# A change to a kernel

A Trainium2 kernel in raw Bass. Each change is traced through the code before it is run; then its result is given, and at the end why.

## The inputs

The reference program's inputs, by name, type and shape:

~~~text
x: float32 [2, 512, 128]
ctx_1024: float32 [2, 77, 128]
L0_xattn_in_proj_w: float32 [384, 128]
L0_xattn_in_proj_b: float32 [384]
L0_xattn_out_w: float32 [128, 128]
L0_xattn_out_b: float32 [128]
L0_xattn_score_w: float32 [1, 128]
L0_xattn_score_b: float32 [1]
L1_xattn_WQ1: float32 [128, 128]
L1_xattn_WK1: float32 [128, 128]
L1_xattn_WV1: float32 [128, 128]
L1_xattn_WQ2: float32 [128, 128]
L1_xattn_WK2: float32 [128, 128]
L1_xattn_WV2: float32 [128, 128]
L1_xattn_W_ff1: float32 [128, 512]
L1_xattn_b_ff1: float32 [512]
L1_xattn_W_ff2: float32 [512, 128]
L1_xattn_b_ff2: float32 [128]
L1_xattn_g1: float32 [128]
L1_xattn_be1: float32 [128]
L1_xattn_g2: float32 [128]
L1_xattn_be2: float32 [128]
L1_xattn_g3: float32 [128]
L1_xattn_be3: float32 [128]
L2_xattn_ln1_g: float32 [128]
L2_xattn_ln1_b: float32 [128]
L2_xattn_sa_wq: float32 [128, 128]
L2_xattn_sa_bq: float32 [128]
L2_xattn_sa_wk: float32 [128, 128]
L2_xattn_sa_bk: float32 [128]
L2_xattn_sa_wv: float32 [128, 128]
L2_xattn_sa_bv: float32 [128]
L2_xattn_sa_wo: float32 [128, 128]
L2_xattn_sa_bo: float32 [128]
L2_xattn_ln2_g: float32 [128]
L2_xattn_ln2_b: float32 [128]
L2_xattn_ca_wq: float32 [128, 128]
L2_xattn_ca_bq: float32 [128]
L2_xattn_ca_wk: float32 [128, 128]
L2_xattn_ca_bk: float32 [128]
L2_xattn_ca_wv: float32 [128, 128]
L2_xattn_ca_bv: float32 [128]
L2_xattn_ca_wo: float32 [128, 128]
L2_xattn_ca_bo: float32 [128]
L2_xattn_ln3_g: float32 [128]
L2_xattn_ln3_b: float32 [128]
L2_xattn_fc1_w: float32 [128, 512]
L2_xattn_fc1_b: float32 [512]
L2_xattn_fc2_w: float32 [512, 128]
L2_xattn_fc2_b: float32 [128]
L3_xattn_ln1_g: float32 [128]
L3_xattn_ln1_b: float32 [128]
L3_xattn_ln2_g: float32 [128]
L3_xattn_ln2_b: float32 [128]
L3_xattn_ln3_g: float32 [128]
L3_xattn_ln3_b: float32 [128]
L3_xattn_a1_wq: float32 [128, 128]
L3_xattn_a1_wk: float32 [128, 128]
L3_xattn_a1_wv: float32 [128, 128]
L3_xattn_a1_wo: float32 [128, 128]
L3_xattn_a1_bo: float32 [128]
L3_xattn_a2_wq: float32 [128, 128]
L3_xattn_a2_wk: float32 [128, 128]
L3_xattn_a2_wv: float32 [128, 128]
L3_xattn_a2_wo: float32 [128, 128]
L3_xattn_a2_bo: float32 [128]
L3_xattn_ff_w1: float32 [128, 1024]
L3_xattn_ff_b1: float32 [1024]
L3_xattn_ff_w2: float32 [512, 128]
L3_xattn_ff_b2: float32 [128]
L3_xattn_d_q1: float32 [1]
L3_xattn_d_k1: float32 [1]
L3_xattn_d_v1: float32 [1]
L3_xattn_d_w1: float32 [1]
L3_xattn_d_q2: float32 [1]
L3_xattn_d_k2: float32 [1]
L3_xattn_d_v2: float32 [1]
L3_xattn_d_w2: float32 [1]
~~~

## The kernel

This version passes the check below. Parts that the changes do not touch are left out, as marked.

~~~python
from contextlib import ExitStack
import numpy as np
import concourse.bass as bass
from concourse import mybir
F32 = mybir.dt.float32
BF16 = mybir.dt.bfloat16
F16 = mybir.dt.float16
I16 = mybir.dt.int16
ALU = mybir.AluOpType
ACT = mybir.ActivationFunctionType
AX = mybir.AxisListType.X
P = 128
D = 128
B, N, M = 2, 512, 77
H = 16
DH = D // H
QB = N // P
T = B * QB
NT = B * N
U = B * H
TOPK = 10
# ... lines 22 to 49 left out
DQ1, DK1, DV1, DW1, DQ2, DK2, DV2, DW2, SCORE_B = range(9)
# ... lines 51 to 85 left out
def build(nc, ins, out, stop=99):
    ctx = ExitStack()
    with ctx:
        def sb(name, shape, dt=F32):
            return ctx.enter_context(nc.sbuf_tensor(name, shape, dt))
# ... lines 91 to 110 left out
        def S(name):
            name = shared.get(name, (name, 0))[0]
            if name not in sems:
                sems[name] = ctx.enter_context(nc.semaphore(name.replace(".", "_")))
            return sems[name]
        rope_dram = nc.inline_tensor(rope_tables(), name="rope_tables").ap()
        x = sb("x", [P, T, D])
        ctx_rows = sb("ctx_rows", [M, B, D])
        col_rows = sb("col_rows", [NCOL, P])
        cols = sb("cols", [P, NCOL])
        rows = sb("rows", [1, len(ROWS), D])
        spread = sb("spread", [P, len(SPREAD), D])
        scalar_row = sb("scalar_row", [1, 9])
        scalars = sb("scalars", [P, 9])
        in_proj = sb("in_proj", [P, 4, D])
        wT = sb("wT", [P, 4, D])
        wsq = sb("wsq", [P, len(SQUARE), D])
        W = {n: wsq[:, i, :] for i, n in enumerate(SQUARE)}
        l1_w1, l1_w2 = sb("l1_w1", [P, FF]), sb("l1_w2", [P, FC, D])
        l2_w1, l2_w2 = sb("l2_w1", [P, FF]), sb("l2_w2", [P, FC, D])
        l3_w1, l3_w2 = sb("l3_w1", [P, 2 * FF]), sb("l3_w2", [P, FC, D])
        cos_t, sin_t = sb("cos_t", [P, N]), sb("sin_t", [P, N])
        ident, ident16 = sb("ident", [P, P]), sb("ident16", [P, P], BF16)
        swap = sb("swap", [P, P])
        hide_q = sb("hide_q", [P, P], BF16)
        band_mask = sb("band_mask", [P, V])
# ... lines 137 to 142 stand in the diff
        e_buf = sb("e_buf", [P, 2, 2048])
        t_buf = sb("t_buf", [P, 2, 2048], BF16)
        pt_buf = sb("pt_buf", [P, 2, 512])
        xT = sb("xT", [P, NT])
        xh = sb("xh", [P, T, D])
        ctxT = sb("ctxT", [P, B * M])
        qT, kT = sb("qT", [P, NT]), sb("kT", [P, NT])
        ta, tb = sb("ta", [P, NT]), sb("tb", [P, NT])
        v_rows = sb("v_rows", [P, T, D])
# ... lines 152 to 157 left out
        vc = sb("vc", [M, 4, B, D])
        vc3 = sb("vc3", [M, B, D], BF16)
# ... lines 160 to 166 left out
        sders = sb("sders", [P, 16])
# ... lines 168 to 175 left out
        onehotT = gel[0:TOPK, :, :].rearrange("r b (t n) -> r b t n", n=P)
        kept = sb("kept", [P, T])
# ... lines 178 to 180 left out
        l0_p = e_buf[0:80, 1, 512:512 + 4 * M].rearrange("p (n m) -> p n m", m=M)
        l0_st = sb("l0_st", [80, 3, 4])
# ... lines 183 to 185 left out
        l0_ao = sb("l0_ao", [TOPK, B, D])
# ... lines 187 to 204 left out
        ps = ctx.enter_context(nc.psum_tensor("ps", [P, 8, 512], F32))
# ... lines 206 to 210 left out
        def row(name):
            return rows[0:1, ROWS.index(name), :]
        def sc(k):
            return scalars[:, k:k + 1]
        def half(a, i):
            return a[:, i * N:(i + 1) * N]
        def half_rows(a, i):
            return a[:, i * QB:(i + 1) * QB, :]
        def turned(n):
            return S(f"L3.turned{n % TURNING}"), 16 * (n // TURNING + 1)
        def bank_rows(k):
            return ps[:, k, :].rearrange("p (t d) -> p t d", d=D)
        x_dram = ins["x"].rearrange("b (t p) d -> p (b t) d", p=P)
        out_dram = out.rearrange("b (t p) d -> p (b t) d", p=P)
        ln_index = {}
        for layer in ("L1", "L2", "L3"):
            for k in range(3):
                ln_index[f"{layer}.ln{k + 1}"] = len(ln_index)
        turns = ["L1.sa", "L1.ca", "L1.ff", "L2.sa", "L2.ca0", "L2.ca", "L2.co", "L2.ff",
                 "L3.sa", "L3.ca0", "L3.ca", "L3.co", "L3.ff"]
# ... lines 231 to 237 stand in the diff
            return pair, g // V, g % V, qb
        final, final_each = {0: ("L0.x", QB), 1: ("L1.ln3.x", 1), 2: ("L2.ff.x", 1)}.get(stop, ("L3.ff.x", 1))
        block = ctx.enter_context(nc.Block())
        @block.sync
        def _(sp):
# ... lines 243 to 246 left out
            sp.dma_start(ctx_rows[:, :, :], ins["ctx_1024"].rearrange("b m d -> m b d")).then_inc(S("ctx.loaded"), 16)
# ... lines 248 to 254 left out
            sp.dma_start(cos_t[:, :], rope_dram[0]).then_inc(S("rope.loaded"), 16)
            sp.dma_start(sin_t[:, :], rope_dram[1]).then_inc(S("rope.loaded"), 16)
# ... lines 257 to 263 left out
            sp.wait_ge(S("L3.vflat.base"), 1)
            sp.wait_ge(S("ctx.quant"), 2)
# ... lines 266 to 268 left out
            if stop >= 3:
# ... lines 270 to 276 left out
                for i in range(T):
                    done, value = turned(PAIRS + i)
                    sp.wait_ge(S("cross.rounded"), i + 1)
                    if i >= len(flat_turned):
                        sp.wait_ge(S("cross.keys"), i - len(flat_turned) + 1)
# ... lines 282 to 288 left out
        def _(pool):
            def select(m, pattern, base, mult, fill, op, src=None):
                return pool.affine_select(out=m, in_=m if src is None else src, compare_op=op, fill=fill, base=base,
                                          pattern=pattern, channel_multiplier=mult)
            pool.memset(ident[:, :], 0.0).then_inc(S("const.base"), 1)
            pool.memset(ident16[:, :], 0.0).then_inc(S("const.base"), 1)
            pool.memset(no_weight[:, :], 0.0).then_inc(S("const.base"), 1)
# ... lines 296 to 305 stand in the diff
            select(head_mask[:, :], [[-DH, H]], 0, 1, 0.0, ALU.is_ge).then_inc(S("const.made"), 1)
            pool.wait_ge(S("const.made"), 4)
            select(head_mask[:, :], [[DH, H]], DH - 1, -1, 0.0, ALU.is_ge).then_inc(S("const.made"), 1)
            sw, idn = (a[:, :].rearrange("p (h s d) -> p h s d", s=2, d=DH // 2) for a in (swap, ident))
            pool.tensor_copy(sw[:, :, 0, :], idn[:, :, 1, :]).then_inc(S("const.made"), 1)
            pool.tensor_copy(sw[:, :, 1, :], idn[:, :, 0, :]).then_inc(S("const.made"), 1)
            pool.memset(neg_max[:, :], 0.0).then_inc(S("heads.base"), 1)
            pool.memset(vc2[:, :, :, DH:DH + 1], 1.0).then_inc(S("heads.base"), 1)
            pool.memset(v_one[:, :, :, :, DH:DH + 1], 1.0).then_inc(S("heads.base"), 1)
            def masked_keys(dst, src, b):
                pool.tensor_tensor(dst[:, b, :, :], src[:, b * M:(b + 1) * M].unsqueeze(1).broadcast_to([P, H, M]),
                                   head_mask[:, :].unsqueeze(2).broadcast_to([P, H, M]), ALU.mult
# ... lines 318 to 323 stand in the diff
                pool.tensor_scalar(km2[:, :, v, :], kc2, band_mask[:, v:v + 1], 0.0, ALU.mult, ALU.add
                                   ).then_inc(S("ctx.masked"), 1)
                pool.tensor_scalar(k12[:, :, v, :], kc2, band_mask[:, v:v + 1], band_one[:, v:v + 1],
                                   ALU.mult, ALU.add).then_inc(S("ctx.masked"), 1)
            pool.wait_ge(S("ctx.quant"), 2)
            for b in range(B):
                masked_keys(km3, kc[:, 3, :], b)
            pool.memset(v_flat[:, :, :, :], 0.0).then_inc(S("L3.vflat.base"), 1)
            def rstds(name):
                for k in range(B):
                    r = rstd[:, k * QB:(k + 1) * QB]
                    pool.wait_ge(S("ln.mv"), B * ln_index[name] + k + 1)
                    pool.tensor_scalar(r, mv[:, k * QB:(k + 1) * QB, 1], EPS, None, ALU.add).then_inc(S("ln.ve"), 1)
                    pool.wait_ge(S("ln.ve"), B * ln_index[name] + k + 1)
                    pool.tensor_tensor(r, r, minus_half[:, :], ALU.pow).then_inc(S("ln.rstd"), 1)
            def post_norm(name, g, be):
                for k in range(B):
                    pool.wait_ge(S(f"{name}.scaled"), count(name, "scaled") + k + 1)
                    pool.tensor_tensor(half_rows(x, k), half_rows(xh, k),
                                       spread[:, be, :].unsqueeze(1).broadcast_to([P, QB, D]), ALU.add
                                       ).then_inc(S(f"{name}.x"), 1)
            def add_bias(name, free, each=1):
                for k in range(B):
                    pool.wait_ge(S(free), count(*free.rsplit(".", 1)) + each * (k + 1))
                    bias = spread[:, SPREAD.index(BIAS[name]), :].unsqueeze(1).broadcast_to([P, QB, D])
                    pool.tensor_tensor(half_rows(x, k), half_rows(x, k), bias, ALU.add).then_inc(S("add.biased"), 1)
            pool.wait_ge(S("spread.loaded"), 16)
            for k in range(3):
                if stop >= 1:
                    if k == 2:
                        for h in range(B):
                            pool.wait_ge(S("state.turned"), state("L1.ff", h))
                            bias = spread[:, SPREAD.index(BIAS["L1.ff"]), :].unsqueeze(1).broadcast_to([P, QB, D])
                            pool.tensor_tensor(half_rows(x, h), half_rows(x, h), bias, ALU.add
                                               ).then_inc(S("add.biased"), 1)
                    rstds(f"L1.ln{k + 1}")
                    post_norm(f"L1.ln{k + 1}", 2 * k, 2 * k + 1)
            def diagonals():
                for b in range(B):
                    for v in range(V):
                        for kb in range(QB):
# ... lines 365 to 369 left out
            def shift_pairs():
                def shift(n):
                    c = 2 * (n % 8)
                    pool.wait_ge(S("ints.nm"), n + 1)
                    pool.tensor_scalar(stats[:, 1, c:c + 2], stats[:, 0, c:c + 2], sders[:, 8:9], None, ALU.mult
                                       ).then_inc(S("ints.m"), 1)
                def rounded(n):
                    pool.wait_ge(S("ints.recip"), n // 2 + 1)
                    if n >= TURNING:
                        pool.wait_ge(*turned(n - TURNING))
                    for j in range(2):
                        c = 2 * (n % 8) + j
                        pool.tensor_scalar(t_rows[n % TURNING][:, j, :], e_ring[n % len(e_ring)][:, j, :],
                                          stats[:, 2, c:c + 1], 0.0, ALU.mult, ALU.add).then_inc(S("ints.rounded"), 1)
# ... lines 384 to 394 left out
            for layer in ("L2", "L3"):
                for k in range(3):
                    if stop >= int(layer[1]):
# ... lines 398 to 401 left out
                        if layer == "L2" and k == 1 and stop >= 3:
                            pool.wait_ge(S("heads.pv"), count("L2.sa", "pv") + 4 * T)
                            pool.memset(v_band[:, :, :, :, :], 0.0).then_inc(S("L3.v.base"), 1)
# ... lines 405 to 409 left out
        def _(pe):
            def turn_state(name, src, ready, each=1):
                for k in range(B):
                    pe.wait_ge(S(ready), count(*ready.rsplit(".", 1)) + each * (k + 1))
                    for t in range(QB):
                        mm = pe.transpose(ps[:, k, t * P:(t + 1) * P], src[:, k * QB + t, :], ident[:, :])
                    mm.then_inc(S("state.turned"), 1)
            def project(name, w, k, bank):
                return pe.matmul(ps[:, bank, :], w, half(xT, k), start=True, stop=True)
            def qkv(name, wq, wk, wv):
                for k in range(B):
                    pe.wait_ge(S("state.T"), state(name, k))
                    project(name, wq, k, 2 + k).then_inc(S(f"{name}.q.mm"), 1)
                    project(name, wk, k, 4 + k).then_inc(S(f"{name}.k.mm"), 1)
                    for t in range(QB):
# ... lines 425 to 431 stand in the diff
                    n = width(i)
                    mm = pe.matmul(ps[:, 2 + i % 2, 0:n], tile(qT, i), keys(i), start=True, stop=not causal)
                    if causal:
                        mm = pe.matmul(ps[:, 2 + i % 2, n - P:n], ident16[:, :], hide_q[:, :], start=False, stop=True)
                    mm.then_inc(S("one.s"), 1)
                def turn(i):
                    pe.wait_ge(S("one.exp"), count(name, "exp") + i + 1)
                    if i >= 2:
                        pe.wait_ge(S("one.pt"), count(name, "pt") + i - 1)
                    n = width(i)
                    for c in range(0, n, P):
                        w = min(P, n - c)
                        mm = pe.transpose(ps[0:w, 4 + i % 2, c:c + P], e_buf[:, i % 2, c:c + w], ident[:, :])
                    mm.then_inc(S("one.t"), 1)
                def outputs(i):
                    pe.wait_ge(S("one.pt"), count(name, "pt") + i + 1)
                    if i >= 2:
                        pe.wait_ge(S("one.x"), count(name, "x") + i - 1)
                    n = width(i)
                    for c in range(0, n, P):
                        w = min(P, n - c)
                        mm = pe.matmul(ps[:, 6 + i % 2, 0:P], pt_buf[0:w, i % 2, c:c + P], values(i, c // P),
                                       start=(c == 0), stop=(c + P >= n))
                    mm.then_inc(S("one.o"), 1)
                pe.wait_ge(S(q_ready), q_count)
# ... lines 457 to 462 stand in the diff
                        outputs(i - 2)
            def feed_forward(name, w1, w2, gated=False):
                pe.wait_ge(S("ffw.loaded"), 96)
                for k in range(B):
                    pe.wait_ge(S("state.T"), state(name, k))
                    for c in range(FC):
                        n = k * FC + c
                        if gated:
                            if n >= 2:
                                pe.wait_ge(S("ff.hid"), count(name, "hid") + n - 1)
                            pe.matmul(ps[:, HIDDEN[2 * (n % 2)], :], tile(w1, c), half(xT, k), start=True, stop=True)
                            mm = pe.matmul(ps[:, HIDDEN[2 * (n % 2) + 1], :], tile(w1, FC + c), half(xT, k),
                                           start=True, stop=True)
                        else:
                            if n >= 4:
                                pe.wait_ge(S("ff.hid"), count(name, "hid") + n - 3)
                            mm = pe.matmul(ps[:, HIDDEN[n % 4], :], tile(w1, c), half(xT, k), start=True, stop=True)
                        mm.then_inc(S("ff.h"), 1)
                for k in range(B):
                    pe.wait_ge(S("ff.hid"), count(name, "hid") + FC * (k + 1))
# ... lines 483 to 487 left out
                    mm.then_inc(S("add.o"), 1)
# ... lines 489 to 491 left out
            def project_rows(name, wo):
                for k in range(B):
                    pe.wait_ge(S("state.T"), state(name, k))
# ... lines 495 to 562 left out
            def cross():
                def scores(i):
                    if i >= 2:
                        pe.wait_ge(S("cross.sub"), i - 1)
# ... lines 567 to 570 left out
                def outputs(i):
                    b, t = divmod(i, QB)
                    pe.wait_ge(S("cross.keys"), i + 1)
# ... lines 574 to 585 left out
            pe.wait_ge(S("const.made"), 7)
            pe.wait_ge(S("x.loaded"), 16)
            for k in range(B):
                for t in range(QB):
                    mm = pe.transpose(ps[:, k, t * P:(t + 1) * P], x[:, k * QB + t, :], ident[:, :])
                mm.then_inc(S("L0.turned"), 1)
            pe.wait_ge(S("cols.loaded"), 16)
            pe.transpose(ps[:, 2, 0:NCOL], col_rows[:, :], ident[0:NCOL, 0:NCOL]).then_inc(S("cols.turned"), 1)
            pe.wait_ge(S("scalars.loaded"), 16)
            pe.matmul(ps[:, 2, 64:73], ones_row[:, :], scalar_row[:, :], start=True, stop=True
                      ).then_inc(S("cols.turned"), 1)
            pe.wait_ge(S("ctx.loaded"), 16)
            for b in range(B):
                mm = pe.transpose(ps[:, 2, 128 + b * M:128 + (b + 1) * M], ctx_rows[:, b, :], ident[0:M, 0:M])
            mm.then_inc(S("cols.turned"), 1)
# ... lines 601 to 603 left out
            mm.then_inc(S("wT.turned"), 1)
            pe.wait_ge(S("L0.z3"), 1)
            pe.wait_ge(S("L0.xT"), B)
# ... lines 607 to 616 left out
            for layer, (wk, wv, bv) in enumerate(ctx_w):
# ... lines 618 to 624 left out
                mm.then_inc(S("ctx.mm"), 1)
            pe.wait_ge(S("ctx.k"), 3)
            pe.matmul(ps[:, 1, 0:B * M], swap[:, :], kc[:, 2, :], start=True, stop=True).then_inc(S("ctx.swapped"), 1)
# ... lines 628 to 632 left out
            for b in range(B):
                for t in range(QB):
                    mm = pe.matmul(ps[:, 3, b * TOPK:(b + 1) * TOPK], x[:, b * QB + t, :], onehot[:, b, t, :],
                                   start=(t == 0), stop=(t == QB - 1))
            mm.then_inc(S("L0.picked"), 1)
            for b in range(B):
                if b == 0:
                    pe.wait_ge(S("ctx.k"), 4)
                    pe.wait_ge(S("ctx.v"), 4)
                for t in range(QB):
                    mm = pe.transpose(ps[0:TOPK, 5 + b, t * P:(t + 1) * P], onehot[:, b, t, :], ident[:, :])
            mm.then_inc(S("L0.onehotT.mm"), 1)
# ... lines 645 to 650 stand in the diff
                    mm = pe.matmul(ps[0:80, 7, (2 * b + c) * M:(2 * b + c + 1) * M],
                                   l0_qblk[:, b, c * 80:(c + 1) * 80], kc[:, 0, b * M:(b + 1) * M],
                                   start=True, stop=True)
            mm.then_inc(S("L0.s"), 1)
            pe.wait_ge(S("L0.p"), 1)
            for n in range(4):
                mm = pe.transpose(ps[0:M, 3, n * 80:(n + 1) * 80], l0_p[:, n, :], ident[0:80, 0:80])
            mm.then_inc(S("L0.t"), 1)
            pe.wait_ge(S("L0.pt"), 1)
            for b in range(B):
                mm = pe.matmul(ps[:, 4, b * 160:(b + 1) * 160], vc[:, 0, b, :], l0_pt[:, b * 160:(b + 1) * 160],
                               start=True, stop=True)
            mm.then_inc(S("L0.oT.mm"), 1)
            pe.wait_ge(S("L0.oT"), 1)
            for b in range(B):
                o = ps[0:TOPK, 7, b * D:(b + 1) * D]
                pe.matmul(o, l0_ot[:, b, :], wT[:, 3, :], start=True, stop=False)
# ... lines 668 to 685 stand in the diff
                    project("L1.ca", W["L1_xattn_WQ2"], k, 2 + k).then_inc(S("L1.ca.q.mm"), 1)
                single_attention("L1.ca", "L1.ca.q", B, lambda i: kc[:, 1, (i // QB) * M:(i // QB + 1) * M],
                                 lambda i: M, lambda i, c: vc[:, 1, i // QB, :], False)
                turn_state("L1.ff", x, "L1.ln2.x")
                feed_forward("L1.ff", l1_w1, l1_w2)
            if stop >= 2:
                turn_state("L2.sa", xh, "L2.ln1.xh")
                qkv("L2.sa", W["L2_xattn_sa_wq"], W["L2_xattn_sa_wk"], W["L2_xattn_sa_wv"])
                for n, src in enumerate((qT, kT)):
                    for k in range(B):
                        pe.wait_ge(S("L2.sa.qk"), 2 * n + k + 1)
                        pe.matmul(ps[:, 2 * n + k, :], swap[:, :], half(src, k), start=True, stop=True
                                  ).then_inc(S("L2.sa.swapped"), 1)
                pe.wait_ge(S("L2.sa.v"), B)
                pe.wait_ge(S("L2.sa.rope"), 2 * B)
                for b in range(B):
                    for v in range(V):
                        pe.wait_ge(S("L2.sa.keys"), v + 1)
# ... lines 704 to 713 left out
                for k in range(B):
                    pe.wait_ge(S("state.T"), state("L2.ca", k))
# ... lines 716 to 720 left out
                pe.wait_ge(S("ctx.masked"), 2 * V + B)
# ... lines 722 to 730 left out
            if stop >= 3:
# ... lines 732 to 734 left out
                def int_scores(n):
                    pair, b, v, qb = pair_of(n)
                    if n >= 3:
                        pe.wait_ge(S("ints.exp"), 2 * (n - 2))
# ... lines 739 to 743 left out
                def int_outputs(n):
                    pair, b, v, qb = pair_of(n)
                    pe.wait_ge(S("ints.pt"), n + 1)
                    if n == PAIRS // B:
                        pe.wait_ge(S("state.T"), state("L3.ca0", 0))
# ... lines 749 to 768 left out
                for k in range(B):
                    pe.wait_ge(S("state.T"), state("L3.ca", k))
# ... lines 771 to 776 left out
        def _(act):
            def copy(o, i, sem):
                act.activation(o, i, ACT.Copy).then_inc(S(sem), 1)
            def state_out(name, g=None, b=None):
                for k in range(B):
                    act.wait_ge(S("state.turned"), turnings(name, k))
                    if g is None:
                        copy(half(xT, k), ps[:, k, :], "state.T")
                    else:
                        act.activation(half(xT, k), ps[:, k, :], ACT.Identity, scale=g, bias=b
                                       ).then_inc(S("state.T"), 1)
            def project_out(dst, mm, bank, sem, bias=None):
                for k in range(B):
                    act.wait_ge(S(mm), k + 1)
                    if bias is None:
                        copy(half(dst, k), ps[:, bank + k, :], sem)
                    else:
                        act.activation(half(dst, k), ps[:, bank + k, :], ACT.Identity, bias=bias).then_inc(S(sem), 1)
            def single_attention(name, width):
                for i in range(T + 1):
                    if i < T:
                        act.wait_ge(S("one.m"), count(name, "m") + i + 1)
                        if i >= 2:
                            act.wait_ge(S("one.t"), count(name, "t") + i - 1)
                        act.activation(e_buf[:, i % 2, 0:width(i)], ps[:, 2 + i % 2, 0:width(i)], ACT.Exp,
                                       bias=stats[:, 1, i:i + 1], scale=ONE_SCALE, accum_out=stats[:, 2, i:i + 1]
                                       ).then_inc(S("one.exp"), 1)
                    if i >= 1:
                        j = i - 1
                        act.wait_ge(S("one.t"), count(name, "t") + j + 1)
                        if j >= 2:
                            act.wait_ge(S("one.o"), count(name, "o") + j - 1)
                        r, n = min(P, width(j)), max(P, width(j))
                        copy(pt_buf[0:r, j % 2, 0:n], ps[0:r, 4 + j % 2, 0:n], "one.pt")
            def hidden(name, func, bias):
                for n in range(B * FC):
                    k, c = divmod(n, FC)
                    act.wait_ge(S("ff.h"), count(name, "h") + n + 1)
                    act.activation(half(hid[:, c, :], k), ps[:, HIDDEN[n % 4], :], func, bias=col(bias, c)
                                   ).then_inc(S("ff.hid"), 1)
# ... lines 817 to 825 left out
            def cross():
                def rounded(i):
                    act.wait_ge(S("cross.scaled"), i + 1)
                    if i >= len(flat_rows):
                        act.wait_ge(*turned(PAIRS + i - len(flat_rows)))
                    act.activation(flat_rows[i % len(flat_rows)][:, 0:FLAT], flat_e[i % len(flat_e)], ACT.Identity
                                   ).then_inc(S("cross.rounded"), 1)
                for i in range(T + FLAT_ROUND_BEHIND):
                    if i < T:
                        act.wait_ge(S("cross.sub"), i + 1)
                        e = flat_e[i % len(flat_e)]
                        act.activation(e, e, ACT.Exp, scale=sders[:, 9:10]).then_inc(S("cross.exp"), 1)
                    if i >= FLAT_ROUND_BEHIND:
                        rounded(i - FLAT_ROUND_BEHIND)
                for b in range(B):
                    act.wait_ge(S("cross.pv"), QB * (b + 1))
                    act.activation(half(xT, b), ps[:, 6 + b, :], ACT.Identity, scale=sders[:, 11:12]
                                   ).then_inc(S("state.T"), 1)
            for k in range(B):
                act.wait_ge(S("L0.turned"), k + 1)
                copy(half(xT, k), ps[:, k, :], "L0.xT")
            act.wait_ge(S("wT.turned"), 1)
            copy(wT[:, :, :].rearrange("p t d -> p (t d)"), ps[:, 3, :], "wT.made")
            act.wait_ge(S("cols.made"), 1)
            for layer, bias in enumerate((col("L0_xattn_in_proj_b", 1), None, col("L2_xattn_ca_bk"), None)):
                act.wait_ge(S("ctx.mm"), layer + 1)
                src = ps[:, (5, 6, 7, 0)[layer], 0:B * M]
                if bias is None:
                    copy(kc[:, layer, :], src, "ctx.k")
                else:
                    act.activation(kc[:, layer, :], src, ACT.Identity, bias=bias).then_inc(S("ctx.k"), 1)
            act.wait_ge(S("L0.picked"), 1)
            copy(l0_xs[:, :], ps[:, 3, 0:B * TOPK], "L0.picked.sb")
            act.wait_ge(S("L0.sub"), 1)
            act.activation(l0_p, l0_p, ACT.Exp, scale=HEAD_SCALE).then_inc(S("L0.exp"), 1)
            act.wait_ge(S("L0.t"), 1)
            copy(l0_pt, ps[0:M, 3, 0:B * 160], "L0.pt")
# ... lines 863 to 869 stand in the diff
                state_out("L1.ca")
                project_out(qT, "L1.ca.q.mm", 2, "L1.ca.q")
                single_attention("L1.ca", lambda i: M)
                state_out("L1.ff")
                hidden("L1.ff", ACT.Relu, "L1_xattn_b_ff1")
            if stop >= 2:
                state_out("L2.sa", col("L2_xattn_ln1_g"), col("L2_xattn_ln1_b"))
                project_out(qT, "L2.sa.q.mm", 2, "L2.sa.qk", col("L2_xattn_sa_bq"))
                project_out(kT, "L2.sa.k.mm", 4, "L2.sa.qk", col("L2_xattn_sa_bk"))
                act.wait_ge(S("L2.sa.rope"), 2 * B)
# ... lines 880 to 883 left out
                state_out("L2.ca0")
                state_out("L2.ca", col("L2_xattn_ln2_g"), col("L2_xattn_ln2_b"))
# ... lines 886 to 890 left out
            if stop >= 3:
                state_out("L3.sa", col("L3_xattn_ln1_g"), col("L3_xattn_ln1_b"))
                def outputs_out(b):
                    act.wait_ge(S("ints.pv"), PAIRS // B * (b + 1))
                    act.activation(half(xT, b), ps[:, 7, :], ACT.Identity, scale=sders[:, 10:11]).then_inc(S("state.T"), 1)
                for n in range(PAIRS):
# ... lines 897 to 899 left out
                    for j in range(2):
                        c = 2 * (n % 8) + j
                        act.activation(e_ring[n % len(e_ring)][:, j, :], ps[:, 2 * (n % 3) + j, :], ACT.Exp,
                                       bias=stats[:, 1, c:c + 1], scale=sders[:, 8:9],
                                       accum_out=stats[:, 3, c:c + 1]).then_inc(S("ints.exp"), 1)
# ... lines 905 to 910 left out
                for n in range(B * FC):
                    c = n % FC
                    act.wait_ge(S("L3.ff.h"), count("L3.ff", "h") + n + 1)
                    if n >= 2:
                        act.wait_ge(S("L3.ff.hid"), count("L3.ff", "hid") + n - 1)
                    act.activation(gel[:, n % 2, :], ps[:, HIDDEN[2 * (n % 2) + 1], :], ACT.Gelu,
                                   bias=col("L3_xattn_ff_b1", FC + c)).then_inc(S("L3.ff.gel"), 1)
        @block.vector
        def _(dve):
            own = [0]
            def then(ins):
                own[0] += 1
                ins.then_inc(S("dve.own"), 1)
                dve.wait_ge(S("dve.own"), own[0])
            def norm(name, ready, each, to=None):
# ... lines 926 to 934 left out
                for k in range(B):
# ... lines 936 to 941 left out
                    else:
                        then(ins)
                        dve.tensor_tensor(half_rows(xh, k), half_rows(xh, k),
                                          spread[:, to, :].unsqueeze(1).broadcast_to([P, QB, D]), ALU.mult
                                          ).then_inc(S(f"{name}.scaled"), 1)
            def add_to_x(name, bank):
                for k in range(B):
                    dve.wait_ge(S(f"{name}.o"), count(name, "o") + k + 1)
                    dve.wait_ge(S(f"{name}.biased"), count(name, "biased") + k + 1)
                    dve.tensor_tensor(half_rows(x, k), bank_rows(bank + k), half_rows(x, k), ALU.add
                                      ).then_inc(S(f"{name}.x"), 1)
            def single_attention(name, width):
                for i in range(T + 2):
                    if i < T:
                        dve.wait_ge(S("one.s"), count(name, "s") + i + 1)
                        then(dve.tensor_reduce(stats[:, 0, i:i + 1], ps[:, 2 + i % 2, 0:width(i)], AX, ALU.max,
# ... lines 958 to 965 stand in the diff
                        dve.scalar_tensor_tensor(x[:, j, :], ps[:, 6 + j % 2, 0:P], stats[:, 3, j:j + 1], x[:, j, :],
                                                 ALU.mult, ALU.add).then_inc(S("one.x"), 1)
            def rotate(dst, raw, swapped, scale, sem, cos=cos_t, sin=sin_t):
                a, b = half_of(dst, ta), half_of(dst, tb)
                dve.scalar_tensor_tensor(a, raw, scale, cos[:, :], ALU.mult, ALU.mult)
                then(dve.scalar_tensor_tensor(b, swapped, scale, sin[:, :], ALU.mult, ALU.mult))
                dve.tensor_tensor(half(dst[0], dst[1]), a, b, ALU.add).then_inc(S(sem), 1)
            def half_of(dst, buf):
                return half(buf, dst[1])
            def in_steps(src, tmp, recip_step):
                then(dve.tensor_scalar(tmp, src, recip_step, MAGIC, ALU.mult, ALU.add))
                then(dve.tensor_scalar(tmp, tmp, MAGIC - ZERO_POINT, MAGIC + QMAX - ZERO_POINT, ALU.max, ALU.min))
            def quantise(dst, src, tmp, recip_step):
                in_steps(src, tmp, recip_step)
                return dve.tensor_scalar(dst, tmp, MAGIC, None, ALU.subtract)
            def head_shifts(name):
                for g in range(B * V):
                    b, v = divmod(g, V)
                    dve.wait_ge(S("heads.maxT"), count(name, "maxT") + g + 1)
                    dve.scalar_tensor_tensor(q_shift[:, b, v, :], half(qT, b), band_mask[:, v:v + 1], ps[:, g, :],
                                             ALU.mult, ALU.add).then_inc(S("heads.qs"), 1)
            def head_outputs(name, blocks):
                for g in range(B * V):
# ... lines 989 to 996 left out
                    dve.tensor_tensor(
                        half_rows(xh, b).rearrange("p t (j v d) -> p t j v d", j=BANDS, v=V)[:, :, :, v, :],
                        o[:, :, :, 0:DH], row_recip[:, g % 2, :, :].unsqueeze(3).broadcast_to([P, QB, BANDS, DH]),
                        ALU.mult).then_inc(S("heads.out"), 1)
            def cross():
                def by_head(a):
                    return a.rearrange("p (h m) -> p h m", m=M)
                def shifted(i):
# ... lines 1005 to 1012 left out
                    for s, (h0, n) in zip(banks, CROSS_GROUPS):
                        ins = dve.tensor_tensor(by_head(flat_e[i % len(flat_e)][:, h0 * M:(h0 + n) * M]), s,
                                                m[:, h0:h0 + n].unsqueeze(2).broadcast_to([P, n, M]), ALU.subtract)
                    ins.then_inc(S("cross.sub"), 1)
                def recips(i):
                    dve.wait_ge(S("cross.exp"), i + 1)
                    then(dve.tensor_reduce(cr_sum[:, i % 4, :], by_head(flat_e[i % len(flat_e)]), AX, ALU.add))
                    then(dve.tensor_scalar(cr_sum[:, i % 4, :], cr_sum[:, i % 4, :], sc(DW2), None, ALU.mult))
                    dve.reciprocal(cr_rec[:, i % 4, :], cr_sum[:, i % 4, :]).then_inc(S("cross.recip"), 1)
                def keys(i):
                    dve.wait_ge(*turned(PAIRS + i))
                    if i >= len(flat_keys):
                        dve.wait_ge(S("cross.pv"), i - len(flat_keys) + 1)
                    dve.tensor_scalar(flat_keys[i % len(flat_keys)], flat_turned[i % len(flat_turned)], QMAX, None,
                                      ALU.min).then_inc(S("cross.keys"), 1)
# ... lines 1028 to 1034 left out
            dve.wait_ge(S("const.made"), 7)
# ... lines 1036 to 1044 left out
            dve.wait_ge(S("cols.turned"), 3)
# ... lines 1046 to 1051 left out
            for k in range(2):
                dve.scalar_tensor_tensor(sders[:, 8 + k:9 + k], sc(4 * k), HEAD_SCALE, sc(4 * k + 1),
                                         ALU.mult, ALU.mult)
                ins = dve.tensor_tensor(sders[:, 10 + k:11 + k], sc(4 * k + 2), sc(4 * k + 3), ALU.mult)
# ... lines 1056 to 1065 left out
            dve.tensor_tensor(tokrank, l0_left, l0_sc, ALU.mult).then_inc(S("L0.rank"), 1)
            dve.wait_ge(S("heads.base"), 3)
            for layer in range(4):
                dve.wait_ge(S("ctx.k"), layer + 1)
                src = ps[0:M, (5, 6, 7, 0)[layer], 160:160 + B * D]
                if layer == 2:
                    dve.tensor_copy(vc2[:, :, :, 0:DH], src.rearrange("p (b h d) -> p b h d", b=B, d=DH)
                                    ).then_inc(S("ctx.v"), 1)
                else:
                    dve.tensor_copy(vc[:, layer, :, :].rearrange("p b d -> p (b d)"), src).then_inc(S("ctx.v"), 1)
            dve.wait_ge(S("L0.rankT"), 1)
            for b in range(B):
                r = ps[:, 4, 0:QB * B].rearrange("p (t b) -> p t b", b=B)[:, :, b]
                ins = dve.tensor_tensor(onehot[:, b, :, :], r.unsqueeze(2).broadcast_to([P, QB, TOPK]),
                                        ranks[:, :].unsqueeze(1).broadcast_to([P, QB, TOPK]), ALU.is_equal)
            ins.then_inc(S("L0.onehot"), 1)
            dve.wait_ge(S("L0.onehot"), 1)
            then(dve.tensor_reduce(kept[:, :], onehot[:, :, :, :].rearrange("p b t r -> p (b t) r"), AX, ALU.add))
            then(dve.tensor_scalar(kept[:, :], kept[:, :], -1.0, 1.0, ALU.mult, ALU.add))
# ... lines 1085 to 1091 stand in the diff
                ins = dve.tensor_tensor(
                    l0_qblk[:, b, :].rearrange("p (h q) -> p h q", q=TOPK),
# ... lines 1094 to 1099 stand in the diff
            kc2 = kc[:, 2, :].rearrange("p (b m) -> p b m", b=B)
            ta2, tb2 = (a[:, 0:B * M].rearrange("p (b m) -> p b m", b=B) for a in (ta, tb))
            dve.tensor_tensor(ta2, kc2, c3, ALU.mult)
            then(dve.tensor_tensor(tb2, ps[:, 1, 0:B * M].rearrange("p (b m) -> p b m", b=B), s3, ALU.mult))
            dve.tensor_tensor(kc2, ta2, tb2, ALU.add).then_inc(S("ctx.rope"), 1)
# ... lines 1105 to 1123 stand in the diff
                                        ps[:, 4, b * 160:(b + 1) * 160].rearrange("p (h q) -> p h q", q=TOPK),
                                        head_mask[:, :].unsqueeze(2).broadcast_to([P, H, TOPK]), ALU.mult)
# ... lines 1126 to 1136 stand in the diff
                    dve.wait_ge(S(f"{name}.v.mm"), k + 1)
                    dve.tensor_copy(dst(k), ps[:, 6 + k, :]).then_inc(S(f"{name}.v"), 1)
            if stop >= 1:
                for k in range(B):
                    dve.wait_ge(S("L1.sa.v.mm"), k + 1)
                    dve.tensor_copy(half_rows(v_rows, k), bank_rows(6 + k)).then_inc(S("L1.sa.v"), 1)
                dve.wait_ge(S("spread.loaded"), 16)
                single_attention("L1.sa", lambda i: (i % QB + 1) * P)
                norm("L1.ln1", "L1.sa.x", QB, to=0)
                dve.wait_ge(S("L1.ln1.x"), count("L1.ln1", "x") + B)
                single_attention("L1.ca", lambda i: M)
                norm("L1.ln2", "L1.ca.x", QB, to=2)
                dve.wait_ge(S("L1.ln2.x"), count("L1.ln2", "x") + B)
                add_to_x("L1.ff", 4)
                norm("L1.ln3", "L1.ff.x", 1, to=4)
            if stop >= 2:
                norm("L2.ln1", "L1.ln3.x", 1)
                dve.wait_ge(S("rope.loaded"), 32)
# ... lines 1155 to 1158 left out
                dve.wait_ge(S("L2.sa.rope"), 2 * B)
                for v in range(V):
                    dve.tensor_scalar(km[:, v, :], kT[:, :], band_mask[:, v:v + 1], None, ALU.mult
                                      ).then_inc(S("L2.sa.keys"), 1)
                for k in range(B):
                    dve.wait_ge(S("L2.sa.v.mm"), k + 1)
                    bv = spread[:, SPREAD.index("L2_xattn_sa_bv"), :].rearrange("p (h d) -> p h d", d=DH)
                    dve.tensor_tensor(v_one[:, :, k, :, 0:DH], ps[:, 6 + k, :].rearrange("p (t h d) -> p t h d", h=H, d=DH),
                                      bv.unsqueeze(1).broadcast_to([P, QB, H, DH]), ALU.add).then_inc(S("L2.sa.v"), 1)
# ... lines 1168 to 1183 left out
                for i in range(T):
# ... lines 1185 to 1189 left out
                    dve.tensor_reduce(nm, s, AX, ALU.max, negate=True).then_inc(S("heads.max"), 1)
# ... lines 1191 to 1195 left out
            if stop >= 3:
                norm("L3.ln1", "L2.ff.x", 1)
                for k in range(B):
# ... lines 1199 to 1205 left out
                    dve.wait_ge(S("L3.v.base"), 1)
# ... lines 1207 to 1214 left out
                for b in range(B):
                    for v in range(V):
                        dve.tensor_scalar(half(k_band[:, v, :], b), half(k_int, b), band_mask[:, v:v + 1], None,
                                          ALU.mult).then_inc(S("L3.kmask"), 1)
# ... lines 1219 to 1223 left out
                def recips(m):
                    s, r = (stats[:, k, 4 * (m % 4):4 * (m % 4) + 4] for k in (3, 2))
                    dve.wait_ge(S("ints.exp"), 4 * (m + 1))
                    then(dve.tensor_scalar(s, s, sc(DW1), None, ALU.mult))
                    dve.reciprocal(r, s).then_inc(S("ints.recip"), 1)
                def keys(n):
                    dve.wait_ge(*turned(n))
# ... lines 1231 to 1251 left out
                for n in range(B * FC):
                    k, c = divmod(n, FC)
                    dve.wait_ge(S("L3.ff.gel"), n + 1)
                    dve.scalar_tensor_tensor(half(hid[:, c, :], k), ps[:, HIDDEN[2 * (n % 2)], :], col("L3_xattn_ff_b1", c),
                                             gel[:, n % 2, :], ALU.add, ALU.mult).then_inc(S("L3.ff.hid"), 1)
                add_to_x("L3.ff", 4)
def kernel(**inputs):
# ... lines 1259 to 1272 left out
    arrays, ins = {}, {}
    for name, value in given.items():
        arrays[f"in_{name}"] = value
        ins[name] = nc.dram_tensor(f"in_{name}", value.shape, mybir.dt.from_np(value.dtype),
# ... lines 1277 to 1281 left out
~~~

## The check

Each version is built for the chip and then run in the instruction-level simulator with its race detector on. The run must end, and the outputs must be finite and agree with the reference within bounds. A version can fail by a data race, a semaphore race, a deadlock, NaN or inf, wrong values, a read of memory that it has not written, or a refusal by the build. The simulator fills memory that was never written with NaN and refuses most reads of bytes that still belong to an earlier tile.

## Change 1, to the kernel above

~~~diff
--- before.py
+++ after.py
@@ -137,6 +137,7 @@
         band_one = sb("band_one", [P, V])
         head_mask = sb("head_mask", [P, H])
         ones_row = sb("ones_row", [1, P])
+        ones_ten = sb("ones_ten", [TOPK, P])
         ranks = sb("ranks", [P, TOPK])
         minus_half = sb("minus_half", [P, QB])
         no_weight = sb("no_weight", [P, BAND], BF16)
@@ -231,7 +232,8 @@
         def state(name, k):
             return B * turns.index(name) + k + 1
         def turnings(name, k):
-            return state(name, k) - B * sum(turns.index(name) > turns.index(by_dims) for by_dims in ("L3.ca0", "L3.co"))
+            by_dims = ("L1.sa", "L3.ca0", "L3.co")
+            return state(name, k) - B * sum(turns.index(name) > turns.index(other) for other in by_dims)
         def pair_of(n):
             m, pair = divmod(n, 2)
             g, qb = divmod(m, QB)
@@ -296,10 +298,11 @@
             pool.memset(hide_q[:, :], 0.0).then_inc(S("const.base"), 1)
             pool.memset(head_mask[:, :], 1.0).then_inc(S("const.base"), 1)
             pool.memset(ones_row[:, :], 1.0).then_inc(S("const.base"), 1)
+            pool.memset(ones_ten[:, :], 1.0).then_inc(S("const.base"), 1)
             pool.memset(minus_half[:, :], -0.5).then_inc(S("const.base"), 1)
             for r in range(TOPK):
                 pool.memset(ranks[:, r:r + 1], float(r + 1)).then_inc(S("const.base"), 1)
-            pool.wait_ge(S("const.base"), 7 + TOPK)
+            pool.wait_ge(S("const.base"), 8 + TOPK)
             select(ident[:, :], [[-1, P]], 0, 1, 1.0, ALU.not_equal).then_inc(S("const.made"), 1)
             select(ident16[:, :], [[-1, P]], 0, 1, 1.0, ALU.not_equal).then_inc(S("const.made"), 1)
             select(hide_q[:, :], [[-1, P]], 0, 1, MASKED, ALU.is_ge).then_inc(S("const.made"), 1)
@@ -318,6 +321,7 @@
                                    ).then_inc(S("ctx.masked"), 1)
             pool.wait_ge(S("const.made"), 7)
             pool.wait_ge(S("bands.made"), 2)
+            pool.wait_ge(S("L0.ao"), 1)
             pool.wait_ge(S("ctx.rope"), 1)
             kc2 = kc[:, 2, :].rearrange("p (b m) -> p b m", b=B)
             for v in range(V):
@@ -425,7 +429,7 @@
                         o = ps[:, 6 + k, t * P:(t + 1) * P]
                         mm = pe.matmul(o, tile(xT, k * QB + t), wv, start=True, stop=True)
                     mm.then_inc(S(f"{name}.v.mm"), 1)
-            def single_attention(name, q_ready, q_count, keys, width, values, causal):
+            def single_attention(name, q_ready, q_count, keys, width, values, causal, between={}):
                 def scores(i):
                     if i >= 2:
                         pe.wait_ge(S("one.exp"), count(name, "exp") + i - 1)
@@ -457,6 +461,8 @@
                 for i in range(T + 2):
                     if i < T:
                         scores(i)
+                    if i in between:
+                        between[i]()
                     if 1 <= i <= T:
                         turn(i - 1)
                     if i >= 2:
@@ -645,6 +651,10 @@
             pe.wait_ge(S("L0.picked.sb"), 1)
             pe.matmul(ps[:, 4, 64:64 + B * TOPK], wT[:, 0, :], l0_xs[:, :], start=True, stop=True
                       ).then_inc(S("L0.q.mm"), 1)
+            pe.wait_ge(S("L0.onehotT"), 1)
+            for b in range(B):
+                pe.matmul(ps[:, 2 * b, :], ones_ten[:, :], onehotT[:, b, :, :].rearrange("r t n -> r (t n)"),
+                          start=True, stop=True).then_inc(S("L0.taken"), 1)
             pe.wait_ge(S("L0.qblk"), 1)
             for b in range(B):
                 for c in range(2):
@@ -668,18 +678,23 @@
                 mm = pe.matmul(o, ones_row[:, 0:TOPK], row("L0_xattn_out_b"), start=False, stop=True)
             mm.then_inc(S("L0.ao.mm"), 1)
             pe.wait_ge(S("L0.ao"), 1)
-            for b in range(B):
+            pe.wait_ge(S("ctx.rope"), 1)
+            pe.wait_ge(S("L0.kept"), B)
+            for b in range(B):
+                pe.matmul(ps[:, b, :], l0_ao[:, b, :], onehotT[:, b, :, :].rearrange("r t n -> r (t n)"),
+                          start=True, stop=True).then_inc(S("L0.putT"), 1)
+            def put_rows(b):
                 for t in range(QB):
-                    mm = pe.matmul(ps[:, 5 + b, t * P:(t + 1) * P], onehotT[:, b, t, :], l0_ao[:, b, :],
+                    mm = pe.matmul(ps[:, b, t * P:(t + 1) * P], onehotT[:, b, t, :], l0_ao[:, b, :],
                                    start=True, stop=True)
                 mm.then_inc(S("L0.put"), 1)
             pe.wait_ge(S("weights.loaded"), 16 * ((len(SQUARE) - 1) // SQUARE_LOAD))
             if stop >= 1:
-                turn_state("L1.sa", x, "L0.x", QB)
                 qkv("L1.sa", W["L1_xattn_WQ1"], W["L1_xattn_WK1"], W["L1_xattn_WV1"])
                 pe.wait_ge(S("L1.sa.v"), B)
                 single_attention("L1.sa", "L1.sa.qk", 2 * B, lambda i: kT[:, (i // QB) * N:(i // QB) * N + (i % QB + 1) * P],
-                                 lambda i: (i % QB + 1) * P, lambda i, c: v_rows[:, (i // QB) * QB + c, :], True)
+                                 lambda i: (i % QB + 1) * P, lambda i, c: v_rows[:, (i // QB) * QB + c, :], True,
+                                 {1: lambda: put_rows(0), 3: lambda: put_rows(1)})
                 turn_state("L1.ca", x, "L1.ln1.x")
                 for k in range(B):
                     pe.wait_ge(S("state.T"), state("L1.ca", k))
@@ -863,7 +878,6 @@
             act.wait_ge(S("L0.ao.mm"), 1)
             copy(l0_ao[:, :, :].rearrange("p b d -> p (b d)"), ps[0:TOPK, 7, 0:B * D], "L0.ao")
             if stop >= 1:
-                state_out("L1.sa")
                 project_out(qT, "L1.sa.q.mm", 2, "L1.sa.qk")
                 project_out(kT, "L1.sa.k.mm", 4, "L1.sa.qk")
                 single_attention("L1.sa", lambda i: (i % QB + 1) * P)
@@ -958,8 +972,12 @@
                                                negate=True))
                         dve.tensor_scalar(stats[:, 1, i:i + 1], stats[:, 0, i:i + 1], ONE_SCALE, None, ALU.mult
                                           ).then_inc(S("one.m"), 1)
+                    if name == "L1.sa" and i in (2, 2 + QB):
+                        put_rows((i - 2) // QB)
                     if i >= 2:
                         j = i - 2
+                        if name == "L1.sa":
+                            dve.wait_ge(S("L0.x"), j + 1)
                         dve.wait_ge(S("one.exp"), count(name, "exp") + j + 1)
                         then(dve.reciprocal(stats[:, 3, j:j + 1], stats[:, 2, j:j + 1]))
                         dve.wait_ge(S("one.o"), count(name, "o") + j + 1)
@@ -1085,7 +1103,7 @@
             dve.wait_ge(S("L0.onehotT.mm"), 1)
             for b in range(B):
                 ins = dve.tensor_copy(onehotT[:, b, :, :].rearrange("p t n -> p (t n)"), ps[0:TOPK, 5 + b, :])
-            then(ins)
+            ins.then_inc(S("L0.onehotT"), 1)
             dve.wait_ge(S("L0.q.mm"), 1)
             then(dve.tensor_scalar(l0_q[:, :], ps[:, 4, 64:64 + B * TOPK], col("L0_xattn_in_proj_b"), None, ALU.add))
             for b in range(B):
@@ -1094,6 +1112,20 @@
                     l0_q[:, b * TOPK:(b + 1) * TOPK].unsqueeze(1).broadcast_to([P, H, TOPK]),
                     head_mask[:, :].unsqueeze(2).broadcast_to([P, H, TOPK]), ALU.mult)
             ins.then_inc(S("L0.qblk"), 1)
+            for b in range(B):
+                dve.wait_ge(S("L0.taken"), b + 1)
+                dve.scalar_tensor_tensor(half(xT, b), ps[:, 2 * b, :], 0.0, half(xT, b), ALU.is_equal, ALU.mult
+                                         ).then_inc(S("L0.kept"), 1)
+            dve.wait_ge(S("L0.s"), 1)
+            s = ps[0:80, 7, 0:4 * M].rearrange("p (n m) -> p n m", m=M)
+            then(dve.tensor_reduce(l0_st[:, 0, :], s, AX, ALU.max))
+            dve.tensor_tensor(l0_p, s, l0_st[:, 0, :].unsqueeze(2).broadcast_to([80, 4, M]), ALU.subtract
+                              ).then_inc(S("L0.sub"), 1)
+            dve.wait_ge(S("L0.exp"), 1)
+            then(dve.tensor_reduce(l0_st[:, 1, :], l0_p, AX, ALU.add))
+            then(dve.reciprocal(l0_st[:, 2, :], l0_st[:, 1, :]))
+            dve.tensor_tensor(l0_p, l0_p, l0_st[:, 2, :].unsqueeze(2).broadcast_to([80, 4, M]),
+                              ALU.mult).then_inc(S("L0.p"), 1)
             dve.wait_ge(S("rope.loaded"), 32)
             dve.wait_ge(S("ctx.swapped"), 1)
             c3, s3 = (a[:, 0:M].unsqueeze(1).broadcast_to([P, B, M]) for a in (cos_t, sin_t))
@@ -1105,19 +1137,6 @@
             dve.wait_ge(S("ctx.rope"), 1)
             dve.wait_ge(S("ctx.k"), 4)
             quantise(kc[:, 3, :], kc[:, 3, :], ta[:, 0:B * M], sders[:, DK2:DK2 + 1]).then_inc(S("ctx.quant"), 1)
-            dve.wait_ge(S("ctx.v"), 4)
-            quantise(vc3[:, :, :].rearrange("p b d -> p (b d)"), vc[:, 3, :, :].rearrange("p b d -> p (b d)"),
-                     tb[0:M, 0:B * D], sders[0:M, DV2:DV2 + 1]).then_inc(S("ctx.quant"), 1)
-            dve.wait_ge(S("L0.s"), 1)
-            s = ps[0:80, 7, 0:4 * M].rearrange("p (n m) -> p n m", m=M)
-            then(dve.tensor_reduce(l0_st[:, 0, :], s, AX, ALU.max))
-            dve.tensor_tensor(l0_p, s, l0_st[:, 0, :].unsqueeze(2).broadcast_to([80, 4, M]), ALU.subtract
-                              ).then_inc(S("L0.sub"), 1)
-            dve.wait_ge(S("L0.exp"), 1)
-            then(dve.tensor_reduce(l0_st[:, 1, :], l0_p, AX, ALU.add))
-            then(dve.reciprocal(l0_st[:, 2, :], l0_st[:, 1, :]))
-            dve.tensor_tensor(l0_p, l0_p, l0_st[:, 2, :].unsqueeze(2).broadcast_to([80, 4, M]),
-                              ALU.mult).then_inc(S("L0.p"), 1)
             dve.wait_ge(S("L0.oT.mm"), 1)
             for b in range(B):
                 ins = dve.tensor_tensor(l0_od[:, b, :, :],
@@ -1126,11 +1145,18 @@
             then(ins)
             dve.tensor_reduce(l0_ot[:, :, :], l0_od[:, :, :, :].rearrange("p b h q -> p b q h"), AX, ALU.add
                               ).then_inc(S("L0.oT"), 1)
-            for b in range(B):
+            dve.wait_ge(S("ctx.v"), 4)
+            quantise(vc3[:, :, :].rearrange("p b d -> p (b d)"), vc[:, 3, :, :].rearrange("p b d -> p (b d)"),
+                     tb[0:M, 0:B * D], sders[0:M, DV2:DV2 + 1]).then_inc(S("ctx.quant"), 1)
+            for b in range(B):
+                dve.wait_ge(S("L0.putT"), b + 1)
+                dve.wait_ge(S("L0.kept"), b + 1)
+                dve.tensor_tensor(half(xT, b), ps[:, b, :], half(xT, b), ALU.add).then_inc(S("state.T"), 1)
+            def put_rows(b):
                 dve.wait_ge(S("L0.put"), b + 1)
                 for t in range(QB):
                     n = b * QB + t
-                    dve.scalar_tensor_tensor(x[:, n, :], x[:, n, :], kept[:, n:n + 1], ps[:, 5 + b, t * P:(t + 1) * P],
+                    dve.scalar_tensor_tensor(x[:, n, :], x[:, n, :], kept[:, n:n + 1], ps[:, b, t * P:(t + 1) * P],
                                              ALU.mult, ALU.add).then_inc(S("L0.x"), 1)
             def values_out(name, dst):
                 for k in range(B):
~~~

### Trace

**Step 1. The hunks in order.**
- New SBUF `ones_ten` [10,128] F32, 512 B per partition.
- `turnings` also subtracts B for every name after "L1.sa".
- Pool: a memset of `ones_ten`; the `const.base` wait goes 17 → 18.
- Pool: a wait on `L0.ao` before the ctx.masked work.
- PE `single_attention` gains `between`, called after `scores(i)`.
- PE: ones_ten matmuls into banks 0 and 2, semaphore `L0.taken`.
- PE: `L0.putT` into banks 0 and 1; `put_rows` moves from banks 5, 6 to 0, 1; `turn_state("L1.sa")` goes.
- ACT: `state_out("L1.sa")` goes.
- DVE: `put_rows` at i = 2 and 6, and a `L0.x` wait per j.
- DVE: `then(ins)` becomes an increment of `L0.onehotT`.
- DVE: `L0.kept` products in xT; the softmax block moves ahead of the rope.
- DVE: the vc3 quantise moves later; the xT add increments `state.T`; `put_rows` becomes a function.

**Step 2. Constants.** The pool memsets that count are ident, ident16, no_weight, hide_q, head_mask, ones_row, ones_ten and minus_half: 8, plus 10 for ranks. The wait is `8 + TOPK` = 18, so `ones_ten` is complete before `const.made` moves. PE waits for `const.made` 7 before any use of it.

**Step 3. The L0.taken matmuls.** Stationary [10,128] and moving [10,512] start at partition 0, and the output is 512 fp32, one bank. The Trainium skill's PSUM page gives one bank per matmul output, which this keeps. Does anything still read bank 0? It held ctx layer 3, and PE waits `ctx.k` 4 and `ctx.v` 4 before the onehotT transposes. Bank 2 held the cols, scalars and ctx transposes. Some of its readers are in lines left out, so that point cannot be fully closed here. `onehotT` comes from the DVE copies, whose last one increments `L0.onehotT`; PE waits for it. DVE instructions complete in queue order, so the first copy is covered.

**Step 4. The kept products.** DVE waits `L0.taken` b+1, then computes `(ps == 0) * xT` in place. One SBUF tensor and one PSUM tensor enter, which is legal. xT came from ACT under `L0.xT`, for which PE waited before the chain leading to `L0.taken`. Earlier PE reads of xT lie ahead of this matmul, and matmuls complete in order.

**Step 5. Reuse of banks 0 and 1.** putT b=0 overwrites bank 0 after `pe.wait_ge(S("L0.kept"), B)`, so DVE has read it. putT b=1 overwrites bank 1, which held the swapped keys; `pe.wait_ge(S("ctx.rope"), 1)` follows the DVE read of them. Both reads are ordered.

**Step 6. Does the moved softmax block form a cycle?** DVE emits `L0.qblk`, then waits `L0.taken`. PE issues taken before its wait on `L0.qblk`, so both advance. PE next emits `L0.s`; DVE gives `L0.sub`, ACT `L0.exp`, DVE `L0.p`. DVE then makes `ctx.rope`, the key quantise and `L0.oT`, and ACT makes `L0.ao`. Pool's new `L0.ao` wait gates only later pool work; nothing DVE needs before `L0.ao` is shown behind it. No cycle here.

**Step 7. state.T.** DVE adds bank b to xT and increments `state.T` to 1, then 2. `qkv` waits state("L1.sa",0)=1 and state("L1.sa",1)=2. ACT's first increment is for L1.ca, behind `state.turned`, which depends on `L1.ln1.x` and so on all of L1.sa. The two engines' increments are therefore ordered.

**Step 8. put_rows by hand.** PE i=1: scores(1) to bank 3, put_rows(0) to bank 0, turn(0) to bank 4. PE i=3: put_rows(1) to bank 1. `qkv` waited for both state.T values, so DVE's reads of banks 0 and 1 are complete. DVE i=2 waits `L0.put` 1 and makes x blocks 0..3, `L0.x` 1..4; then j=0 waits `L0.x` 1. At i=6 blocks 4..7 give `L0.x` 8, and j=4 waits 5. At i=9, j=7 waits 8. The closure is defined before the call. This part is ordered.

**Step 9. state.turned after the removal.** Its increments come from `turn_state`, and L1.sa no longer calls that. The values are now L1.ca 1, 2; L1.ff 3, 4; L2.sa 5, 6. On ACT, `turnings("L1.ca",0)` = 3 − 2 = 1 and `turnings("L1.ff",1)` = 6 − 2 = 4, which match. Does every waiter use `turnings`?

**Step 10. The pool waiter.** For k == 2, pool has `pool.wait_ge(S("state.turned"), state("L1.ff", h))`, and no hunk alters it. `turns.index("L1.ff")` is 2, so the values are 2·2+0+1 = 5 and then 6. Before the change L1.ff supplied exactly 5 and 6. Now L1.ff ends at 4.

**Step 11. Can 5 still arrive from L2.sa?** PE reaches `turn_state("L2.sa", xh, "L2.ln1.xh")` and must wait for xh from DVE's `norm("L2.ln1", "L1.ln3.x", 1)`. `L1.ln3.x` is incremented by pool's `post_norm("L1.ln3", ...)`, after the blocked wait in program order. DVE also stops sooner: `add_to_x("L1.ff", 4)` waits for `L1.ff.biased`, and pool's bias add carries that increment behind the same wait. So pool waits on PE, PE on DVE and DVE on pool. ACT finishes `hidden` and then waits for the L2.sa turning. No timing breaks the circle.

**Step 12. Remaining places.** qkv banks 2..7: the readers of 3, 4 and 7 are closed through `L0.ao`'s chain, and those of 5, 6 by `L0.onehotT`. The vc3 quantise uses tb after DVE's wait on `ctx.rope`. SBUF grows by 512 B; the total cannot be formed. Four semaphore names are added; their total also cannot be formed.

**Step 13. Weighing.** Nothing printed before L1's third norm shows a race; bank 2's unseen readers leave a small doubt. The pool wait for 5 when only 4 can be reached is certain on every schedule. The forecast is a deadlock in L1's feed-forward, with pool, DVE, PE and ACT all stopped.

Verdict before the run: it deadlocks (chance of passing: 3 in 100).

### Result

The version deadlocked.

~~~text
DeadlockException: Deadlock detected!
simulate(): machine quiescent with 65 timeline(s) still parked — deadlock:
  core 0 I-100: parked on SemWait { wait: SyncWait { sync_type: semaphore, id: 115, ant_name: Some("ints_rounded"), wait_mode: sem_ge_imm, wait_value: Some(2), wait_reg: None }, receive_overhead_ns: 0 }
  core 0 I-1356: parked on SemWait { wait: SyncWait { sync_type: semaphore, id: 138, ant_name: Some("norm_xh"), wait_mode: sem_ge_imm, wait_value: Some(1), wait_reg: None }, receive_overhead_ns: 29 }
  core 0 I-3704: parked on SemWait { wait: SyncWait { sync_type: semaphore, id: 136, ant_name: Some("state_turned"), wait_mode: sem_ge_imm, wait_value: Some(5), wait_reg: None }, receive_overhead_ns: 8 }
~~~

## Trying a fix

Step 10 found it: `state_turned` parked at 5 is the pool wait on `state("L1.ff", h)`, while L1.ff now ends at 4. The other two printed waits likely lie downstream; 65 are parked. The wait must use `turnings`, giving 3 and 4; no other printed waiter is stale.

~~~diff
--- before.py
+++ after.py
@@ -357,5 +357,5 @@
                     if k == 2:
                         for h in range(B):
-                            pool.wait_ge(S("state.turned"), state("L1.ff", h))
+                            pool.wait_ge(S("state.turned"), turnings("L1.ff", h))
                             bias = spread[:, SPREAD.index(BIAS["L1.ff"]), :].unsqueeze(1).broadcast_to([P, QB, D])
                             pool.tensor_tensor(half_rows(x, h), half_rows(x, h), bias, ALU.add
~~~

`turnings("L1.ff", h)` is 5 - 2 = 3 and 6 - 2 = 4, the values PE reaches after transposing each half of x, so pool adds the bias only after those reads and the circle opens. No space or semaphore is added. What remains is a fault that the deadlock hid: a stale count in left-out lines, or reuse of bank 2 or of the memory under `onehotT`. These are possible but less likely than a pass. Chance of passing: 85 in 100.

The patched version passed the check.

The patched version passes, so `turnings` cures the deadlock and no hidden fault failed the check; it was not run on a chip. The bias still waits for the transposes that read x, with no added order, and no part of the change is given up. The cause's "`state_turned` parked at 5 is the pool wait" is not established: ACT's `state_out("L2.sa", ...)` also waits there for `turnings("L2.sa", 0)` = 7 - 2 = 5.

## Why change 1 failed

The rule is the code's own semaphore arithmetic: a wait on a counting semaphore can pass only if the increments it counts can come without the waiter's own later work. Before the change the same pool line was right, because `turn_state("L1.sa", x, "L0.x", QB)` supplied two increments that brought L1.ff to 5 and 6. A chip would hang too, because the circle holds on every schedule; not run.

The trace in hindsight. The forecast was right. Step 10 decided it, and step 11 closed the circle. Recounted: `turnings` gives 1, 2 for L1.ca, 3, 4 for L1.ff and 5, 6 for L2.sa, as step 9 implies; 8 memsets plus 10 ranks make 18.

The message alone does not single out the pool line, since ACT's wait in step 11 has the same value; that the pool line is at fault is shown by the patched version, which changes that line alone. Step 3 left bank 2's unseen readers open. The patched version keeps those matmuls and the race detector let them through, which closes that doubt for the simulator only. The space and semaphore totals in step 12 rested on left-out lines; the patched version built with both.

To carry over. When a change removes a producer's increments from a shared counting semaphore, list every wait on that semaphore on every engine and recompute each value, above all those that bypass a helper which the change corrects.
